# A change to a kernel

A Trainium2 kernel in Tile. Each change is traced through the code before it is run; then its result is given, and at the end why.

## The reference

~~~python
import numpy as np
import jax
import jax.numpy as jnp
def _softmax(x, axis=-1):
    return jax.nn.softmax(x, axis=axis)
def _gelu(x):
    return jax.nn.gelu(x, approximate=True)
def _silu(x):
    return jax.nn.silu(x)
def _sigmoid(x):
    return jax.nn.sigmoid(x)
def _layernorm(x, axis=-1, eps=1e-5):
    m = jnp.mean(x, axis=axis, keepdims=True)
    v = jnp.var(x, axis=axis, keepdims=True)
    return (x - m) / jnp.sqrt(v + eps)
def _scatter_add(tgt, idx, src, axis=0):
    return tgt.at[idx].add(src)
def _segment_sum(src, seg, n):
    return jax.ops.segment_sum(src, seg, n)
kernel_name = 'mk_adj_preln_d2_adj_256_83421f'
def setup_inputs(seed: int = 0):
    np.random.seed(seed)
    _w = jnp.asarray
    def _rec_inputs():
        import jax
        import jax.numpy as jnp
        _gk = jax.random.key(seed)
        x = -0.0005207 + 1.001 * jax.random.normal(jax.random.fold_in(_gk, 1), (8, 2048, 256), jnp.float32)
        _a = jax.random.bernoulli(jax.random.fold_in(_gk, 2), 0.015625, (2048, 2048))
        _a = jnp.logical_or(_a, jnp.swapaxes(_a, -1, -2))
        _a = jnp.logical_or(_a, jnp.eye(2048, dtype=bool))
        adj = _a.astype(jnp.int32)
        return x, adj
    x, adj = _rec_inputs()
    def _L0_gnn_setup():
        import jax, jax.numpy as jnp
        import numpy as np
        import math
        CHUNK = 256
        NUM_HEADS = 4
        EPS = 1e-05
        key = jax.random.key(seed)
        ks = jax.random.split(key, 12)
        B, N, F = (4, 2048, 256)
        x = jax.random.normal(ks[0], (B, N, F), dtype=jnp.float32)
        adj_matrix = jax.random.randint(ks[1], (N, N), 0, 2, dtype=jnp.int32)
        s = 1.0 / math.sqrt(F)
        Wq = jax.random.normal(ks[2], (F, F), dtype=jnp.float32) * s
        bq = jnp.zeros((F,), dtype=jnp.float32)
        Wk = jax.random.normal(ks[3], (F, F), dtype=jnp.float32) * s
        bk = jnp.zeros((F,), dtype=jnp.float32)
        Wv = jax.random.normal(ks[4], (F, F), dtype=jnp.float32) * s
        bv = jnp.zeros((F,), dtype=jnp.float32)
        Wo = jax.random.normal(ks[5], (F, F), dtype=jnp.float32) * s
        bo = jnp.zeros((F,), dtype=jnp.float32)
        gamma = jnp.ones((F,), dtype=jnp.float32)
        beta = jnp.zeros((F,), dtype=jnp.float32)
        return {'x': x, 'adj_matrix': adj_matrix, 'Wq': Wq, 'bq': bq, 'Wk': Wk, 'bk': bk, 'Wv': Wv, 'bv': bv, 'Wo': Wo, 'bo': bo, 'gamma': gamma, 'beta': beta}
    _L0_gnn_all = _L0_gnn_setup()
    _L0_gnn_in = {k: v for k, v in _L0_gnn_all.items() if k in ('Wq', 'bq', 'Wk', 'bk', 'Wv', 'bv', 'Wo', 'bo', 'gamma', 'beta', )}
    del _L0_gnn_all
    def _L1_gnn_setup():
        import jax, jax.numpy as jnp
        import numpy as np
        IN_DIM = 256
        OUT_DIM = 64
        NUM_HEADS = 4
        ALPHA = 0.2
        NEG_INF = -9000000000000000.0
        key = jax.random.key(seed)
        k1, k2, k3, k4 = jax.random.split(key, 4)
        B, N = (4, 2048)
        h = jax.random.normal(k1, (B, N, IN_DIM), dtype=jnp.float32)
        adj = jax.random.randint(k2, (N, N), 0, 2, dtype=jnp.int32)
        W = jax.random.normal(k3, (IN_DIM, NUM_HEADS * OUT_DIM), dtype=jnp.float32) * (1.0 / np.sqrt(IN_DIM))
        a = jax.random.normal(k4, (2 * OUT_DIM,), dtype=jnp.float32) * (1.0 / np.sqrt(2 * OUT_DIM))
        return {'h': h, 'adj': adj, 'W': W, 'a': a}
    _L1_gnn_all = _L1_gnn_setup()
    _L1_gnn_in = {k: v for k, v in _L1_gnn_all.items() if k in ('W', 'a', )}
    del _L1_gnn_all
    return {
        "x": x,
        "adj": adj,
        "L0_gnn_Wq": _L0_gnn_in["Wq"],
        "L0_gnn_bq": _L0_gnn_in["bq"],
        "L0_gnn_Wk": _L0_gnn_in["Wk"],
        "L0_gnn_bk": _L0_gnn_in["bk"],
        "L0_gnn_Wv": _L0_gnn_in["Wv"],
        "L0_gnn_bv": _L0_gnn_in["bv"],
        "L0_gnn_Wo": _L0_gnn_in["Wo"],
        "L0_gnn_bo": _L0_gnn_in["bo"],
        "L0_gnn_gamma": _L0_gnn_in["gamma"],
        "L0_gnn_beta": _L0_gnn_in["beta"],
        "L1_gnn_W": _L1_gnn_in["W"],
        "L1_gnn_a": _L1_gnn_in["a"],
    }
def reference(x, adj, L0_gnn_Wq, L0_gnn_bq, L0_gnn_Wk, L0_gnn_bk, L0_gnn_Wv, L0_gnn_bv, L0_gnn_Wo, L0_gnn_bo, L0_gnn_gamma, L0_gnn_beta, L1_gnn_W, L1_gnn_a):
    import jax
    import jax.numpy as jnp
    def _L0_gnn_ref(x, adj_matrix, Wq, bq, Wk, bk, Wv, bv, Wo, bo, gamma, beta):
        import jax, jax.numpy as jnp
        import numpy as np
        import math
        CHUNK = 256
        NUM_HEADS = 4
        EPS = 1e-05
        B, N, Fin = x.shape
        H = NUM_HEADS
        Dout = Wq.shape[0]
        Dh = Dout // H
        Nc = N // CHUNK
        q = (x @ Wq.T + bq).reshape(B, N, H, Dh).transpose(0, 2, 1, 3)
        k = (x @ Wk.T + bk).reshape(B, N, H, Dh).transpose(0, 2, 1, 3)
        v = (x @ Wv.T + bv).reshape(B, N, H, Dh).transpose(0, 2, 1, 3)
        kc = k.reshape(B, H, Nc, CHUNK, Dh)
        vc = v.reshape(B, H, Nc, CHUNK, Dh)
        scores = jnp.einsum('bhnd,bhjcd->bhnjc', q, kc) / jnp.sqrt(jnp.asarray(Dh, dtype=q.dtype))
        scores = jnp.clip(scores, -10.0, 10.0)
        mask = adj_matrix.reshape(N, Nc, CHUNK)[None, None]
        scores = jnp.where(mask == 0, jnp.asarray(-10.0, scores.dtype), scores)
        attn = jax.nn.softmax(scores, axis=-1)
        ctx = jnp.einsum('bhnjc,bhjcd->bhnd', attn, vc)
        ctx = ctx.transpose(0, 2, 1, 3).reshape(B, N, Dout)
        out = ctx @ Wo.T + bo
        out = out + x
        mu = jnp.mean(out, axis=-1, keepdims=True)
        var = jnp.mean(jnp.square(out - mu), axis=-1, keepdims=True)
        out = (out - mu) * jax.lax.rsqrt(var + EPS) * gamma + beta
        return out
    def _L1_gnn_ref(h, adj, W, a):
        import jax, jax.numpy as jnp
        import numpy as np
        IN_DIM = 256
        OUT_DIM = 64
        NUM_HEADS = 4
        ALPHA = 0.2
        NEG_INF = -9000000000000000.0
        B, N, _ = h.shape
        H, D = (NUM_HEADS, OUT_DIM)
        q = (h @ W).reshape(B, N, H, D)
        a_src, a_dst = (a[:D], a[D:])
        e_src = jnp.einsum('bnhd,d->bnh', q, a_src)
        e_dst = jnp.einsum('bnhd,d->bnh', q, a_dst)
        e = e_src[:, :, None, :] + e_dst[:, None, :, :]
        e = jnp.where(e >= 0, e, ALPHA * e)
        mask = (adj > 0)[None, :, :, None]
        e = jnp.where(mask, e, NEG_INF)
        attn = jax.nn.softmax(e, axis=2)
        h_prime = jnp.einsum('bijh,bjhd->bihd', attn, q)
        return jax.nn.elu(h_prime.reshape(B, N, H * D))
    h = jnp.maximum(_layernorm(x, axis=-1), 0.0)
    x = x + _L0_gnn_ref(h, adj, L0_gnn_Wq, L0_gnn_bq, L0_gnn_Wk, L0_gnn_bk, L0_gnn_Wv, L0_gnn_bv, L0_gnn_Wo, L0_gnn_bo, L0_gnn_gamma, L0_gnn_beta)
    h = jnp.maximum(_layernorm(x, axis=-1), 0.0)
    x = x + _L1_gnn_ref(h, adj, L1_gnn_W, L1_gnn_a)
    return x
_drawn_inputs = setup_inputs
def setup_inputs(seed=0):
    import zlib
    import numpy as np
    out = dict(_drawn_inputs(seed))
    spreads = {'L0_gnn_bq': (0.0, 0.8),
     'L0_gnn_bk': (0.0, 0.8),
     'L0_gnn_bv': (0.0, 0.1),
     'L0_gnn_bo': (0.0, 0.401),
     'L0_gnn_gamma': (1.0, 0.2),
     'L0_gnn_beta': (0.0, 0.1)}
    factors = {'L1_gnn_a': 4.396}
    for name, (base, spread) in spreads.items():
        noise = np.random.default_rng([zlib.crc32(name.encode()), seed]).standard_normal(out[name].shape)
        drawn = base * np.exp(spread * noise) if base else spread * noise
        out[name] = jnp.asarray(drawn.astype(out[name].dtype))
    for name, factor in factors.items():
        out[name] = (out[name] * factor).astype(out[name].dtype)
    return out
~~~

## The kernel

This version passes the check below. Parts that the changes do not touch are left out, as marked.

~~~python
from contextlib import ExitStack
import concourse.bass as bass
import concourse.tile as tile
from concourse import mybir
from concourse.masks import make_identity
from concourse._compat import with_exitstack
F32 = mybir.dt.float32
BF16 = mybir.dt.bfloat16
I32 = mybir.dt.int32
FP8 = mybir.dt.float8e5
AF = mybir.ActivationFunctionType
ALU = mybir.AluOpType
PSUM = bass.MemoryType.PSUM
P = 128
EPS = 1e-5
GONE = -float(2**53)
NEG_MAX = -3.0e38
EDGE = 80.0
FULL = 57344.0
SHIFT = 30.0
def bcast(ap, axis, n):
    ap = ap.unsqueeze(axis)
    shape = list(ap.shape)
    shape[axis] = n
    return ap.broadcast_to(shape)
def mean_rstd(nc, small, mv, n, tag):
    rstd = small.tile([P, n], F32, tag=tag, name=tag)
    nc.vector.tensor_scalar(rstd, mv[:, :, 1], EPS, None, ALU.add)
    nc.scalar.activation(rstd, rstd, AF.Sqrt)
    nc.vector.reciprocal(rstd, rstd)
    return rstd
def row_stats(nc, small, mv, row):
    st = small.tile([P, 6], F32, tag="st", name="st")
    nc.vector.bn_stats(st, row)
    nc.vector.bn_aggr(mv, st)
@with_exitstack
def gnn_layer(ctx, tc, x, adj, Wq, bq, Wk, bk, Wv, bv, Wo, bo, gamma, beta, x1, ident, dram):
    nc = tc.nc
    B, N, F = x.shape
    H = 4
    DH = F // H
    QB = 512
    NQB = N // QB
    NKT = N // P
    NCH = N // 256
    NT = QB // P
    FC = F // P
    const = ctx.enter_context(tc.tile_pool(name="g_const", bufs=1))
    rows = ctx.enter_context(tc.tile_pool(name="g_rows", bufs=6))
    work = ctx.enter_context(tc.tile_pool(name="g_work", bufs=2))
    small = ctx.enter_context(tc.tile_pool(name="g_small", bufs=4))
    ps_big = ctx.enter_context(tc.tile_pool(name="g_ps_big", bufs=2, space=PSUM))
    ps_one = ctx.enter_context(tc.tile_pool(name="g_ps_one", bufs=1, space=PSUM))
    def aux(dtype=F32):
        n = 512 if dtype == F32 else 1024
        return ps_one.tile([P, n], dtype, tag="aux", name="aux")
    ctx.enter_context(tc.manual_schedule())
    identb = const.tile([P, P], BF16, tag="identb", name="identb")
    nc.vector.tensor_copy(identb, ident)
    ones = const.tile([P, 32], F32, tag="ones", name="ones")
    nc.vector.memset(ones, 1.0)
    ones3 = const.tile([3, P], BF16, tag="ones3", name="ones3")
    nc.vector.memset(ones3, 1.0)
    def load_x(b, blk):
        xb = rows.tile([P, NT, F], F32, tag="x", name="x", bufs=3)
        nc.sync.dma_start(
            xb, x[b, blk * QB : (blk + 1) * QB, :].rearrange("(t p) f -> p t f", p=P)
        )
        return xb
    stats = {}
    def ahead(b):
        coming = load_x(b, 0)
        for blk in range(NQB):
            xb = coming
            if blk + 1 < NQB:
                coming = load_x(b, blk + 1)
            yield xb
    def statistics(b):
        mv = small.tile([P, NKT, 2], F32, tag="mv", name="mv", bufs=2)
        for blk, xb in enumerate(ahead(b)):
            if blk == 0:
                yield True
            for t in range(NT):
                row_stats(nc, small, mv[:, blk * NT + t, :], xb[:, t, :])
                if t % 2:
                    yield True
        rstd = small.tile([P, NKT], F32, tag="rstd", name="rstd", bufs=3)
        nc.vector.tensor_scalar(rstd, mv[:, :, 1], EPS, None, ALU.add)
        nc.scalar.activation(rstd, rstd, AF.Sqrt)
        yield True
        nc.vector.reciprocal(rstd, rstd)
        off = small.tile([P, NKT], F32, tag="off", name="off", bufs=3)
        nc.vector.scalar_tensor_tensor(off, mv[:, :, 0], -1.0, rstd, ALU.mult, ALU.mult)
        stats[b] = rstd, off
    wT = {}
    for name, w in (("q", Wq), ("k", Wk), ("v", Wv), ("o", Wo)):
        raw = work.tile([P, FC, F], F32, tag="o", name="w_raw")
        nc.sync.dma_start(raw, w.rearrange("(c p) f -> p c f", p=P))
        if name == "o":
            got = work.tile([P, FC, F], F32, tag="o", name="w_halves")
            for oc in range(FC):
                nc.vector.tensor_copy(
                    got[:, oc, :].rearrange("p (s h d) -> p h s d", s=2, h=H),
                    raw[:, oc, :].rearrange("p (h s d) -> p h s d", s=2, h=H),
                )
            raw = got
        ps = aux().rearrange("p (c f) -> p c f", c=2)
        for oc in range(FC):
# ... lines 109 to 112 left out
        wT[name] = const.tile([P, FC, F], F32, tag=f"w{name}", name=f"w{name}")
        nc.scalar.copy(wT[name], ps)
    bcol = {}
    for name, v in (("q", bq), ("k", bk)):
        bcol[name] = const.tile([P, FC], F32, tag=f"b{name}", name=f"b{name}")
        nc.sync.dma_start(bcol[name], v.rearrange("(c p) -> p c", p=P))
    brow = {}
    for name, v in (("v", bv), ("gamma", gamma), ("beta", beta)):
        brow[name] = const.tile([P, F], F32, tag=f"r{name}", name=f"r{name}")
        nc.sync.dma_start(brow[name], v.partition_broadcast(P))
    rest = work.tile([1, F], F32, tag="o", name="bo")
    nc.sync.dma_start(rest, bo.unsqueeze(0))
    bo_parts = work.tile([1, 3, F], BF16, tag="o", name="bo_parts")
# ... lines 126 to 129 left out
    bo3 = const.tile([3, F], BF16, tag="bo3", name="bo3")
    nc.sync.dma_start(bo3, bo_parts)
    limit = [
        const.tile([P, NKT, QB], FP8, tag=f"limit{qb}", name=f"limit{qb}") for qb in range(NQB)
    ]
    made = []
    def make_limit(qb):
        def load(t, half):
            q0 = qb * QB + t * P
            a = rows.tile([P, 1024], I32, tag="E", name="adj_in", bufs=8)
            nc.sync.dma_start(a, adj[q0 : q0 + P, half * 1024 : (half + 1) * 1024])
            return a
        parts = [(t, half) for t in range(NT) for half in range(2)]
        coming = load(*parts[0])
        yield True
        for k, (t, half) in enumerate(parts):
            a = coming
            if k + 1 < len(parts):
                coming = load(*parts[k + 1])
            m = work.tile([P, 1024], BF16, tag="o", name="mask_in")
            nc.vector.tensor_scalar(m, a, 0.0, 2.0 * EDGE, ALU.not_equal, ALU.mult)
            ps = aux(BF16).rearrange("p (k q) -> p k q", q=P)
            for j in range(8):
                nc.tensor.transpose(ps[:, j, :], m[:, j * P : (j + 1) * P], identb)
            nc.scalar.activation(
                limit[qb][:, half * 8 : (half + 1) * 8, t * P : (t + 1) * P],
                ps, AF.Copy, bias=-EDGE, saturate=False,
            )
            if k + 1 == len(parts):
                made.append(qb)
            yield
    def project(b, qs, ks, vs):
        rstd, off = stats[b]
        def normal(blk, xb, two):
            hs = []
            for t in (2 * two, 2 * two + 1):
                n = blk * NT + t
                h = work.tile([P, F], F32, tag="h", name="h", bufs=4)
                nc.scalar.activation(
                    h, xb[:, t, :], AF.Relu, scale=rstd[:, n : n + 1], bias=off[:, n : n + 1]
                )
                hs.append(h)
            return hs
        for blk, xb in enumerate(ahead(b)):
            while b and here[0] < (b - 1) * NQB * NCH + (NCH, 2 * NCH, 3 * NCH + 2, 4 * NCH - 1)[blk]:
                yield False
            if blk == 0:
                yield True
            hs = normal(blk, xb, 0)
            yield True
            hT = work.tile([P, FC, QB], F32, tag="hT", name="hT", bufs=1)
            for two in range(NT // 2):
                ps = aux().rearrange("p (t c r) -> p c t r", t=2, c=FC)
                for u in range(2):
# ... lines 184 to 187 left out
                nc.scalar.copy(
                    hT[:, :, two * 256 : (two + 1) * 256].rearrange("p c (t r) -> p c t r", t=2), ps
                )
                if two == 0:
                    hs = normal(blk, xb, 1)
                yield
            for name, to in (("q", qs), ("k", ks)):
                r = rows.tile(
                    [P, FC, QB], F32, tag=name, name=f"{name}T", bufs=4 if name == "q" else 6
                )
                for oc in range(FC):
# ... lines 199 to 207 left out
                    nc.scalar.activation(
                        r[:, oc, :], ps, AF.Identity, bias=bcol[name][:, oc : oc + 1]
                    )
                    if oc == FC - 1:
                        to.append(r)
                    yield
            r = rows.tile([P, NT, F], F32, tag="v", name="v")
            for two in range(NT // 2):
                ps = aux().rearrange("p (t f) -> p t f", t=2)
                for u in range(2):
                    t = 2 * two + u
                    for ic in range(FC):
                        nc.tensor.matmul(
# ... lines 221 to 226 left out
                nc.vector.tensor_tensor(
                    r[:, 2 * two : 2 * two + 2, :], ps, bcast(brow["v"], 1, 2), ALU.add
                )
                if two == 1:
                    vs.append(r)
                yield
    def scores(qb, kt, hp, qs, ks):
        ps = ps_big.tile([P, 2, QB], F32, tag="big", name="big")
        for hh in range(2):
            own = slice(hh * DH, (hh + 1) * DH)
            nc.tensor.matmul(
                ps[:, hh, :],
                ks[kt // NT][own, hp, (kt % NT) * P : (kt % NT + 1) * P],
                qs[qb][own, hp, :],
                start=True,
                stop=True,
            )
        e = rows.tile([P, 2, QB], F32, tag="E", name="E", bufs=8)
        nc.vector.scalar_tensor_tensor(
            e, ps, -EDGE, bcast(limit[qb][:, kt, :], 1, 2), ALU.max, ALU.min
        )
        nc.scalar.activation(e, e, AF.Exp, scale=0.125)
        return e
    def weigh(kt, es, vs, both, first):
        for part in range(2):
            for h in range(H):
                mine = slice(h * DH + 32 * part, h * DH + 32 * part + 32)
                nc.tensor.matmul(
                    both[32 * h : 32 * h + 32, part, :],
                    vs[kt // NT][:, kt % NT, mine],
                    es[h // 2][:, h % 2, :],
                    start=first,
                    stop=not first,
                )
    def add_up(es, sums):
        for h in range(H):
            nc.tensor.matmul(
                sums[32 * h : 32 * h + 32, :], ones, es[h // 2][:, h % 2, :], start=True, stop=True
            )
    def evacuate(both, sums):
        c = work.tile([P, 2, QB], F32, tag="c", name="c", bufs=3)
        nc.scalar.copy(c, both)
        s = work.tile([P, QB], F32, tag="s", name="s", bufs=1)
        nc.scalar.copy(s, sums)
        got = small.tile([P, 16], F32, tag="sum", name="sum")
        nc.sync.dma_start(got, s[0:P:32, :].rearrange("h (j i) -> h j i", i=16))
        return c, got
    def invert(got):
        nc.vector.reciprocal(got, got)
        held = dram.tile([H, QB], F32, tag="inv", name="inv", bufs=3)
        nc.sync.dma_start(held.rearrange("h (j i) -> (h j) i", i=16), got)
        return held
    def spread(held):
        r = work.tile([P, QB], F32, tag="r", name="r")
        for h in range(H):
            nc.sync.dma_start(r[32 * h : 32 * h + 32, :], held[h, :].partition_broadcast(32))
        return r
    def accumulate(acc, c, r, first):
        nc.vector.tensor_tensor(acc if first else c, c, bcast(r, 1, 2), ALU.mult)
        if not first:
            nc.gpsimd.tensor_tensor(acc, acc, c, ALU.add)
    def finish(b, qb, acc):
        rstd, off = stats[b]
        xb = load_x(b, qb)
        yield True
        o = work.tile([P, NT, F], F32, tag="o", name="o")
        mv2 = small.tile([P, NT, 2], F32, tag="mv2", name="mv2", bufs=2)
        def residual(two):
            for t in (2 * two, 2 * two + 1):
                n = qb * NT + t
                nc.scalar.activation(
                    o[:, t, :], xb[:, t, :], AF.Relu, scale=rstd[:, n : n + 1], bias=off[:, n : n + 1]
                )
        residual(0)
        yield True
        for two in range(NT // 2):
            ps = aux().rearrange("p (t f) -> p t f", t=2)
            for u in range(2):
                t = 2 * two + u
                for part in range(2):
                    nc.tensor.matmul(
                        ps[:, u, :],
                        acc[:, part, t * P : (t + 1) * P],
                        wT["o"][:, part, :],
                        start=(part == 0),
                        stop=False,
                    )
                nc.tensor.matmul(ps[:, u, :], ones3, bo3, start=False, stop=True)
            mine = o[:, 2 * two : 2 * two + 2, :]
            nc.vector.tensor_tensor(mine, mine, ps, ALU.add)
            if two == 0:
                residual(1)
            yield
            for u in range(2):
                t = 2 * two + u
                row_stats(nc, small, mv2[:, t, :], o[:, t, :])
            if two == 0:
                yield True
        rstd2 = small.tile([P, NT], F32, tag="rstd2", name="rstd2")
        nc.vector.tensor_scalar(rstd2, mv2[:, :, 1], EPS, None, ALU.add)
        nc.scalar.activation(rstd2, rstd2, AF.Sqrt)
        yield True
        nc.vector.reciprocal(rstd2, rstd2)
        for t in range(NT):
            nc.vector.tensor_scalar(
                o[:, t, :], o[:, t, :], mv2[:, t, 0:1], rstd2[:, t : t + 1],
                ALU.subtract, ALU.mult,
            )
        nc.gpsimd.tensor_tensor(o, o, bcast(brow["gamma"], 1, NT), ALU.mult)
        nc.gpsimd.tensor_tensor(o, o, bcast(brow["beta"], 1, NT), ALU.add)
        nc.gpsimd.tensor_tensor(o, o, xb, ALU.add)
        nc.gpsimd.dma_start(
            x1[b][qb * QB : (qb + 1) * QB, :].rearrange("(t p) f -> p t f", p=P), o
        )
        yield True
    aside = []
    here = [0]
    def advance(light=True):
        for steps_of in list(aside):
            got = next(steps_of, aside)
            if got is None or got and not light:
                return True
            if got is True:
                return advance(False) or True
            if got is aside:
                aside.remove(steps_of)
        return False
    def drain(until=lambda: False):
        while not until() and advance():
            pass
    qkv = {}
    def batch(b):
        yield from statistics(b)
        qkv[b] = ([], [], [])
        yield from project(b, *qkv[b])
    steps = [(b, qb, c) for b in range(B) for qb in range(NQB) for c in range(NCH)]
    aside.append(make_limit(0))
    drain()
    aside.append(batch(0))
    accs = {}
    def prepared(step):
        b, qb, c = step
        drain(lambda: qb in made and b in qkv and len(qkv[b][1]) > c // 2)
        qs, ks, _ = qkv[b]
        tiles = []
        for kt in (2 * c, 2 * c + 1):
            tiles.append([scores(qb, kt, hp, qs, ks) for hp in range(2)])
            if len(tiles) < 2:
                yield tiles[0]
        for hp in range(2):
            both = work.tile([P, 2, QB], F32, tag=f"add{hp}", name=f"add{hp}", bufs=1)
            nc.gpsimd.tensor_tensor(both, tiles[0][hp], tiles[1][hp], ALU.add)
            tiles.append(both)
        yield tiles[1]
        yield tiles[2:]
    ready = list(prepared(steps[0]))
    evacuated, inverted, spread_out = [], None, []
    for n in range(len(steps) + 2):
        coming = prepared(steps[n + 1]) if n + 1 < len(steps) else iter(())
        following = []
        here[0] = n
        if n < len(steps):
            b, qb, c = steps[n]
            if b == 0 and c == 0 and qb + 1 < NQB:
                aside.append(make_limit(qb + 1))
            if (qb, c) == (0, 2) and b + 1 < B:
                aside.append(batch(b + 1))
            drain(lambda: len(qkv[b][2]) > c // 2)
            both = ps_one.tile([P, 2, QB], F32, tag="both", name="both")
            sums = ps_one.tile([P, QB], F32, tag="sums", name="sums")
        for k in range(2):
            following += [e for e in (next(coming, None),) if e]
            if n < len(steps):
                weigh(2 * c + k, ready[k], qkv[b][2], both, k == 0)
                if k == 1:
                    add_up(ready[2], sums)
            if k == 1:
                taken = spread_out.pop() if spread_out else None
                if evacuated:
                    step, chunk, got = evacuated.pop()
                    inverted = step, chunk, invert(got)
                if taken:
                    (b0, qb0, c0), chunk, r = taken
                    if c0 == 0:
                        accs[qb0] = work.tile([P, 2, QB], F32, tag="acc", name="acc")
                    accumulate(accs[qb0], chunk, r, c0 == 0)
                    if c0 == NCH - 1:
                        aside.insert(0, finish(b0, qb0, accs[qb0]))
                if n < len(steps):
                    evacuated.append((steps[n], *evacuate(both, sums)))
                if inverted:
                    spread_out.append((*inverted[:2], spread(inverted[2])))
                    inverted = None
            advance()
        ready = following + list(coming)
    drain()
@with_exitstack
def gat_fast(ctx, tc, x1, adj, W, a, out, ident, dram, verdict):
    nc = tc.nc
    B, N, F = out.shape
    H = 4
    D = F // H
    BLK = 512
    NB = N // BLK
    NT = BLK // P
    NI = N // P
    FC = F // P
    const = ctx.enter_context(tc.tile_pool(name="f_const", bufs=1))
    rows = ctx.enter_context(tc.tile_pool(name="f_rows", bufs=6))
    work = ctx.enter_context(tc.tile_pool(name="f_work", bufs=2))
    small = ctx.enter_context(tc.tile_pool(name="f_small", bufs=2))
    ps_ctx = ctx.enter_context(tc.tile_pool(name="f_ps_ctx", bufs=1, space=PSUM))
    ps_pj = ctx.enter_context(tc.tile_pool(name="f_ps_pj", bufs=1, space=PSUM))
    def pj(dtype=F32):
        return ps_pj.tile([P, 1024 if dtype == F32 else 2048], dtype, tag="pj", name="pj")
    identb = const.tile([P, P], BF16, tag="identb", name="identb")
    nc.vector.tensor_copy(identb, ident)
    ones = const.tile([P, 32], F32, tag="ones", name="ones")
    nc.vector.memset(ones, 1.0)
    worst = const.tile([P, 2], F32, tag="worst", name="worst")
    nc.vector.memset(worst, 0.0)
    mask = const.tile([P, NI, N], FP8, tag="mask", name="mask")
    for i in range(NI):
        raw = rows.tile([P, N], I32, tag="e", name="adj_in")
        nc.sync.dma_start(raw, adj[i * P : (i + 1) * P, :])
        m = work.tile([P, N], BF16, tag="z", name="mask_in", bufs=1)
        nc.vector.tensor_scalar(m, raw, 0.0, None, ALU.is_gt)
        ps = pj(BF16).rearrange("p (k q) -> p k q", q=P)
        for k in range(NI):
            nc.tensor.transpose(ps[:, k, :], m[:, k * P : (k + 1) * P], identb)
        nc.scalar.activation(mask[:, :, i * P : (i + 1) * P], ps, AF.Copy, scale=FULL, saturate=False)
    w_sb = const.tile([P, FC, F], F32, tag="w", name="w")
    nc.sync.dma_start(w_sb, W.rearrange("(c p) f -> p c f", p=P))
    a_sb = const.tile([P, 2, D], F32, tag="a", name="a")
    nc.sync.dma_start(a_sb, a.rearrange("(s d) -> s d", s=2).partition_broadcast(P))
    wa = const.tile([P, FC, 64], F32, tag="wa", name="wa")
    nc.vector.memset(wa, 0.0)
    for ic in range(FC):
        for s in range(2):
            prod = small.tile([P, H, D], F32, tag="prod", name="prod")
            nc.vector.tensor_tensor(
                prod, w_sb[:, ic, :].rearrange("p (h d) -> p h d", h=H), bcast(a_sb[:, s, :], 1, H), ALU.mult
            )
            nc.vector.tensor_reduce(
                wa[:, ic, 32 * s : 32 * s + H], prod, mybir.AxisListType.X, ALU.add
            )
    def load_x(b):
        xs = []
        for blk in range(NB):
            xb = rows.tile([P, NT, F], F32, tag="x", name="x", bufs=4)
            nc.sync.dma_start(
                xb, x1[b][blk * BLK : (blk + 1) * BLK, :].rearrange("(t p) f -> p t f", p=P)
            )
            xs.append(xb)
        return xs
    def stats(xs):
        mv = small.tile([P, NI, 2], F32, tag="mv", name="mv")
        for n in range(NI):
            row_stats(nc, small, mv[:, n, :], xs[n // NT][:, n % NT, :])
        return mv, mean_rstd(nc, small, mv, NI, "rstd")
    def turn(blk, xs, mv, rstd):
        ps = pj().rearrange("p (c f) -> p c f", c=2)
        for t in range(NT):
            n = blk * NT + t
            h = work.tile([P, F], F32, tag="h", name="h")
            nc.vector.tensor_scalar(
                h, xs[blk][:, t, :], mv[:, n, 0:1], rstd[:, n : n + 1], ALU.subtract, ALU.mult
            )
            for c in range(FC):
# ... lines 496 to 498 left out
        hT = work.tile([P, FC, BLK], F32, tag="hT", name="hT", bufs=1)
        nc.scalar.activation(hT, ps, AF.Relu)
        return hT
    def queries(hT):
# ... lines 503 to 512 left out
        qn = rows.tile([P, NT, F], F32, tag="qn", name="qn", bufs=8)
        nc.scalar.copy(qn, ps)
        return qn
    def terms(blk, hT, er):
        ps = pj()[:64, :BLK]
        for ic in range(FC):
            nc.tensor.matmul(
                ps, wa[:, ic, :], hT[:, ic, :], start=(ic == 0), stop=(ic == FC - 1)
            )
        nc.vector.tensor_copy(er[:, blk * BLK : (blk + 1) * BLK], ps)
    def spread(b, er):
        nc.vector.tensor_reduce(er[:, N : N + 1], er[:, :N], mybir.AxisListType.X, ALU.max)
        nc.vector.tensor_reduce(er[:, N + 1 : N + 2], er[:, :N], mybir.AxisListType.X, ALU.min)
        held = dram.tile([2 * H, N + 2], F32, tag=f"er{b}", name=f"er{b}")
        nc.sync.dma_start(held[:H, :], er[:H, :])
        nc.sync.dma_start(held[H:, :], er[32 : 32 + H, :])
        gm = small.tile([P, 2 * H, 2], F32, tag="gm", name="gm")
# ... lines 530 to 533 left out
        off = small.tile([P, H], F32, tag="off", name="off")
        nc.vector.tensor_scalar(off, gm[:, H:, 0], -0.2, -SHIFT, ALU.mult, ALU.add)
        up = small.tile([P, 2, H], F32, tag="up", name="up")
        nc.vector.tensor_tensor(up[:, 0, :], gm[:, :H, 0], gm[:, H:, 0], ALU.add)
        nc.vector.tensor_tensor(up[:, 1, :], gm[:, H:, 0], gm[:, H:, 1], ALU.subtract)
        nc.vector.tensor_scalar(up[:, 1, :], up[:, 1, :], 0.25, None, ALU.mult)
        most = small.tile([P, 1], F32, tag="most", name="most")
        nc.vector.tensor_reduce(most, up, mybir.AxisListType.XY, ALU.max)
        nc.vector.tensor_tensor(worst[:, 0:1], worst[:, 0:1], most, ALU.max)
        up_col = small.tile([P, NI, H], F32, tag="up_col", name="up_col")
        low_col = small.tile([P, NI, H], F32, tag="low_col", name="low_col")
        nc.vector.tensor_tensor(up_col, ps[:, :, 32 : 32 + H], bcast(off, 1, NI), ALU.add)
        nc.vector.scalar_tensor_tensor(
            low_col, ps[:, :, 32 : 32 + H], 0.2, bcast(off, 1, NI), ALU.mult, ALU.add
        )
        nc.scalar.activation(low_col, low_col, AF.Exp)
        return held, up_col, low_col
    def sources(held, hp):
        es = []
        for hh in range(2):
            e = rows.tile([P, N], F32, tag="es", name="es", bufs=4)
            nc.sync.dma_start(e, held[2 * hp + hh, :N].partition_broadcast(P))
            es.append(e)
        return es
    def weights(jt, hp, es, up_col, low_col):
        got = []
        for hh in range(2):
            h = 2 * hp + hh
            e = rows.tile([P, N], F32, tag="e", name="e")
            nc.scalar.activation(e, es[hh], AF.Exp, scale=0.8, bias=up_col[:, jt, h : h + 1])
            nc.vector.scalar_tensor_tensor(
                e, e, low_col[:, jt, h : h + 1], mask[:, jt, :], ALU.max, ALU.min
            )
            got.append(e)
        return got
    def weigh(jt, hp, es, qn, acc, den):
        first, last = jt == 0, jt == NI - 1
# ... lines 571 to 589 left out
    def evacuate(acc, den):
        cT = work.tile([P, NB, BLK], F32, tag="cT", name="cT", bufs=1)
        dT = work.tile([P, 2, BLK], F32, tag="dT", name="dT", bufs=1)
        for blk in range(NB):
            nc.scalar.copy(cT[:, blk, :], acc[:, blk, :])
        for s in range(2):
            nc.vector.tensor_copy(dT[:, s, :], den[:, s, :])
        return cT, dT
    def inverse(dT):
# ... lines 599 to 604 left out
        r = small.tile([P, NI, 2], F32, tag="r", name="r")
# ... lines 606 to 611 left out
        most = small.tile([P, 1], F32, tag="most", name="most_r")
# ... lines 613 to 615 left out
    def half(to, blk, hp):
        mine = to[blk * BLK : (blk + 1) * BLK, hp * P : (hp + 1) * P]
        return mine.rearrange("(t p) f -> p t f", p=P)
    def finish(b, hp, two, cT, r):
        ps = pj().rearrange("p (n f) -> p n f", f=P)
        for n in range(8):
            nc.tensor.transpose(
                ps[:, n, :], cT[:, 2 * two + n // NT, (n % NT) * P : (n % NT + 1) * P], ident
            )
        xh = []
        for k in range(2):
            xh.append(work.tile([P, NT, P], F32, tag="xh", name="xh"))
            nc.sync.dma_start(xh[k], half(x1[b], 2 * two + k, hp))
        z = work.tile([P, 8, P], F32, tag="z", name="z", bufs=1)
        nc.vector.tensor_tensor(
            z.rearrange("p n (h d) -> p (n h) d", h=2),
            ps.rearrange("p n (h d) -> p (n h) d", h=2),
            bcast(r[:, 8 * two : 8 * two + 8, :].rearrange("p n h -> p (n h)"), 2, D),
            ALU.mult,
        )
        low = work.tile([P, 8, P], F32, tag="low", name="low", bufs=1)
        nc.scalar.activation(low, z, AF.Relu, scale=-1.0)
        nc.scalar.activation(low, low, AF.Exp, scale=-1.0)
        nc.vector.scalar_tensor_tensor(z, z, 0.0, low, ALU.max, ALU.add)
        for k in range(2):
            nc.vector.scalar_tensor_tensor(
                xh[k], z[:, k * NT : (k + 1) * NT, :], -1.0, xh[k], ALU.add, ALU.add
            )
            nc.sync.dma_start(half(out[b], 2 * two + k, hp), xh[k])
    def preparation(b, got):
        xs = load_x(b)
        mv, rstd = stats(xs)
        er = work.tile([64, N + 2], F32, tag="er", name="er", bufs=1)
        qn = []
        for blk in range(NB):
            hT = turn(blk, xs, mv, rstd)
            yield
            qn.append(queries(hT))
            yield
            terms(blk, hT, er)
            yield
        held, up_col, low_col = spread(b, er)
        got.append((qn, held, up_col, low_col))
        yield
    def ending(b, hp, acc, den):
        cT, dT = evacuate(acc, den)
        yield
        r = inverse(dT)
        yield
        for two in range(2):
            finish(b, hp, two, cT, r)
            yield
    got = []
    for _ in preparation(0, got):
        pass
    qn, held, up_col, low_col = got.pop()
    es = {0: sources(held, 0)}
    ready = weights(0, 0, es[0], up_col, low_col)
    end = iter(())
    for b in range(B):
        prepare = iter(())
        for hp in range(2):
            acc = ps_ctx.tile([P, NB, BLK], F32, tag="acc", name="acc")
            den = ps_ctx.tile([P, 2, BLK], F32, tag="den", name="den")
            for jt in range(NI):
                now = ready
                if hp == 0 and jt == 4:
                    es[1] = sources(held, 1)
                if hp == 0 and jt == 5 and b + 1 < B:
                    prepare = preparation(b + 1, got)
                if jt + 1 < NI:
                    ready = weights(jt + 1, hp, es[hp], up_col, low_col)
                elif hp == 0:
                    ready = weights(0, 1, es[1], up_col, low_col)
                else:
                    for _ in prepare:
                        pass
                    if got:
                        after = got.pop()
                        es = {0: sources(after[1], 0)}
                        ready = weights(0, 0, es[0], after[2], after[3])
                if next(end, end) is end:
                    next(prepare, None)
                weigh(jt, hp, now, qn, acc, den)
            for _ in end:
# ... lines 701 to 707 left out
    bad = small.tile([P, 2], F32, tag="bad", name="bad")
    nc.vector.tensor_scalar(bad[:, 0:1], worst[:, 0:1], 50.0, None, ALU.is_gt)
    nc.vector.tensor_scalar(bad[:, 1:2], worst[:, 1:2], 1e35, None, ALU.is_gt)
    ps = pj()
    nc.tensor.matmul(ps[:1, :2], ones[:, 0:1], bad, start=True, stop=True)
    total = small.tile([1, 1], F32, tag="total", name="total")
    nc.vector.tensor_reduce(total, ps[:1, :2], mybir.AxisListType.X, ALU.add)
    nc.vector.tensor_scalar(verdict, total, 0.0, None, ALU.is_gt)
@with_exitstack
def gat_layer(ctx, tc, x1, adj, W, a, out, ident):
    nc = tc.nc
    B, N, F = out.shape
    H = 4
    D = F // H
    BLK = 512
    NB = N // BLK
    NT = BLK // P
    NI = N // P
    FC = F // P
    const = ctx.enter_context(tc.tile_pool(name="a_const", bufs=1))
    rows = ctx.enter_context(tc.tile_pool(name="a_rows", bufs=5))
    wide = ctx.enter_context(tc.tile_pool(name="a_wide", bufs=3))
    work = ctx.enter_context(tc.tile_pool(name="a_work", bufs=2))
    small = ctx.enter_context(tc.tile_pool(name="a_small", bufs=4))
    ps_big = ctx.enter_context(tc.tile_pool(name="a_ps_big", bufs=2, space=PSUM))
    ps_pj = ctx.enter_context(tc.tile_pool(name="a_ps_pj", bufs=1, space=PSUM))
    ps_o = ctx.enter_context(tc.tile_pool(name="a_ps_o", bufs=2, space=PSUM))
    def load_x(b, blk):
        xb = rows.tile([P, NT, F], F32, tag="x", name="x")
        nc.sync.dma_start(
            xb, x1[b][blk * BLK : (blk + 1) * BLK, :].rearrange("(t p) f -> p t f", p=P)
        )
        return xb
    first = [load_x(0, blk) for blk in range(NB)]
    w_sb = const.tile([P, FC, F], F32, tag="w", name="w")
    nc.sync.dma_start(w_sb, W.rearrange("(c p) f -> p c f", p=P))
    a_src = const.tile([P, 2], F32, tag="a_src", name="a_src")
    nc.vector.memset(a_src, 0.0)
    a_col = const.tile([P, 1], F32, tag="a_col", name="a_col")
# ... lines 747 to 750 left out
    a_dst = const.tile([P, P], F32, tag="a_dst", name="a_dst")
    nc.vector.tensor_copy(a_dst, a_col.broadcast_to([P, P]))
    mask = []
    for i in range(NI):
        raw = wide.tile([P, N], I32, tag="wide", name="adj_in")
        nc.sync.dma_start(raw, adj[i * P : (i + 1) * P, :])
        m = const.tile([P, N], BF16, tag=f"mask{i}", name=f"mask{i}")
        nc.vector.tensor_scalar(m, raw, 0.0, GONE, ALU.is_le, ALU.mult)
        mask.append(m)
    def pj():
        return ps_pj.tile([P, 1024], F32, tag="pj", name="pj")
    def project(xb):
        mv = small.tile([P, NT, 2], F32, tag="mv", name="mv", bufs=2)
        for t in range(NT):
            row_stats(nc, small, mv[:, t, :], xb[:, t, :])
        rstd = mean_rstd(nc, small, mv, NT, "rstd")
        ps = pj().rearrange("p (c f) -> p c f", c=2)
        for t in range(NT):
            h = work.tile([P, F], F32, tag="h", name="h")
            nc.vector.tensor_scalar(h, xb[:, t, :], mv[:, t, 0:1], 0.0, ALU.subtract, ALU.max)
            nc.scalar.activation(h, h, AF.Copy, scale=rstd[:, t : t + 1])
            for c in range(FC):
                nc.tensor.transpose(
                    ps[:, c, t * P : (t + 1) * P], h[:, c * P : (c + 1) * P], ident
                )
        hT = work.tile([P, FC, BLK], F32, tag="hT", name="hT", bufs=1)
# ... lines 777 to 787 left out
        qn = rows.tile([P, NT, F], F32, tag="qn", name="qn", bufs=7)
# ... lines 789 to 799 left out
        qT = rows.tile([P, FC, BLK], F32, tag="qT", name="qT", bufs=4)
        nc.scalar.copy(qT, ps)
        ps = pj()[:, : NT * H].rearrange("p (t h) -> p t h", h=H)
        for t in range(NT):
            for oc in range(FC):
                nc.tensor.matmul(
                    ps[:, t, 2 * oc : 2 * oc + 2],
                    qT[:, oc, t * P : (t + 1) * P],
                    a_src,
                    start=True,
                    stop=True,
                )
        es = small.tile([P, NT, H], F32, tag="es", name="es", bufs=8)
        nc.vector.tensor_scalar(es, ps, 0.8, None, ALU.mult)
        return xb, qn, qT, es
    def destinations(h, blocks):
        own = slice((h % 2) * D, (h % 2 + 1) * D)
        ed = work.tile([P, N], F32, tag="ed", name="ed")
        ed02 = work.tile([P, N], F32, tag="ed02", name="ed02")
        for two in range(NB // 2):
            ps = pj()
            for k in range(2):
                nc.tensor.matmul(
                    ps[:, k * BLK : (k + 1) * BLK],
                    a_dst[own, :],
                    blocks[2 * two + k][2][own, h // 2, :],
                    start=True,
                    stop=True,
                )
            cols = slice(two * 1024, (two + 1) * 1024)
            nc.vector.tensor_copy(ed[:, cols], ps)
            nc.scalar.activation(ed02[:, cols], ps, AF.Copy, scale=0.2)
        return ed, ed02
    def attend(h, i, ed, ed02, blocks):
        es = blocks[i // NT][3]
        e = wide.tile([P, N], F32, tag="wide", name="e")
        nc.vector.scalar_tensor_tensor(
            e, ed, es[:, i % NT, h : h + 1], ed02, ALU.add, ALU.max
        )
        top = small.tile([P, 1], F32, tag="top", name="top")
        nc.vector.tensor_tensor_reduce(
            e, e, mask[i], 1.0, NEG_MAX, ALU.add, ALU.max, top
        )
        nc.vector.tensor_scalar(top, top, -1.0, None, ALU.mult)
        return e, top
    def exponentials(e, top):
        den = small.tile([P, 1], F32, tag="den", name="den")
        nc.scalar.activation(e, e, AF.Exp, bias=top, accum_out=den)
        return den
    def turn(e):
        eT = []
        for half in range(2):
            ps = ps_big.tile([P, 8, P], F32, tag="eT", name="eT_ps")
            for k in range(8):
                j = half * 8 + k
                nc.tensor.transpose(ps[:, k, :], e[:, j * P : (j + 1) * P], ident)
            t = wide.tile([P, 8, P], F32, tag="eT", name="eT")
            nc.scalar.copy(t, ps)
            eT.append(t)
        return eT
    def weigh(h, eT, blocks):
        ps = ps_o.tile([P, D], F32, tag="o", name="o_ps")
        for j in range(NI):
            nc.tensor.matmul(
                ps,
                eT[j // 8][:, j % 8, :],
                blocks[j // NT][1][:, j % NT, h * D : (h + 1) * D],
                start=(j == 0),
                stop=(j == NI - 1),
            )
        return ps
    def finish(b, h, i, ps, den, blocks):
        r = small.tile([P, 1], F32, tag="r", name="r")
        nc.vector.reciprocal(r, den)
        lo = small.tile([P, D], F32, tag="lo", name="lo", bufs=2)
        hi = small.tile([P, D], F32, tag="hi", name="hi", bufs=2)
        nc.vector.tensor_scalar(lo, ps, r, 0.0, ALU.mult, ALU.min)
        nc.vector.tensor_scalar(hi, ps, r, 0.0, ALU.mult, ALU.max)
        nc.scalar.activation(lo, lo, AF.Exp)
        nc.gpsimd.tensor_scalar(lo, lo, -1.0, None, ALU.add)
        nc.gpsimd.tensor_tensor(hi, hi, lo, ALU.add)
        xb = blocks[i // NT][0]
        mine = xb[:, i % NT, h * D : (h + 1) * D]
        nc.gpsimd.tensor_tensor(mine, mine, hi, ALU.add)
        if h == H - 1 and i % NT == NT - 1:
            blk = i // NT
            nc.gpsimd.dma_start(
                out[b, blk * BLK : (blk + 1) * BLK, :].rearrange("(t p) f -> p t f", p=P), xb
            )
    blocks = [project(xb) for xb in first]
    steps = [(h, i) for h in range(H) for i in range(NI)]
# ... lines 891 to 921 left out
):
    nc = tc.nc
    B, N, F = x.shape
    const = ctx.enter_context(tc.tile_pool(name="const", bufs=1))
    dram = ctx.enter_context(tc.tile_pool(name="dram", bufs=1, space=bass.MemoryType.DRAM))
    ident = const.tile([P, P], F32, tag="ident", name="ident")
    make_identity(nc, ident)
    x1 = [dram.tile([N, F], F32, tag=f"x1_{b}", name=f"x1_{b}") for b in range(B)]
    gnn_layer(tc, x, adj, Wq, bq, Wk, bk, Wv, bv, Wo, bo, gamma, beta, x1, ident, dram)
    verdict = const.tile([1, 1], I32, tag="verdict", name="verdict")
# ... lines 932 to 934 left out
_INS = [
# ... lines 936 to 938 left out
_OUTS = [((8, 2048, 256), "float32")]
def kernel(**inputs):
# ... lines 941 to 947 left out
    for name in _INS:
        v = _np.ascontiguousarray(inputs[name])
        arrays[f"in_{name}_dram"] = v
        args.append(
            nc.dram_tensor(
# ... lines 953 to 955 left out
    for i, (shape, dtype) in enumerate(_OUTS):
        dt = _mybir.dt.from_np(_np.dtype(dtype))
        args.append(nc.dram_tensor(f"out_{i}_dram", shape, dt, kind="ExternalOutput").ap())
# ... lines 959 to 961 left out
    got = tuple(r.results[0][f"out_{i}_dram"] for i in range(len(_OUTS)))
    return got[0]
~~~

## The check

Each version is built for the chip and then run in the instruction-level simulator with its race detector on. The run must end, and the outputs must be finite and agree with the reference within bounds. A version can fail by a data race, a semaphore race, a deadlock, NaN or inf, wrong values, a read of memory that it has not written, or a refusal by the build. The simulator fills memory that was never written with NaN and refuses most reads of bytes that still belong to an earlier tile. Tile gives a tile its slot at its first write; tiles of one tag take their slots in the order in which the code first writes them, while other ready work may be reordered; a deadlock over slots is found when the kernel is built.

## Change 1, to the kernel above

~~~diff
--- before.py
+++ after.py
@@ -61,6 +61,8 @@
     nc.vector.memset(ones, 1.0)
     ones3 = const.tile([3, P], BF16, tag="ones3", name="ones3")
     nc.vector.memset(ones3, 1.0)
+    eps = const.tile([P, 1], F32, tag="eps", name="eps")
+    nc.vector.memset(eps, EPS)
     def load_x(b, blk):
         xb = rows.tile([P, NT, F], F32, tag="x", name="x", bufs=3)
         nc.sync.dma_start(
@@ -80,18 +82,21 @@
         for blk, xb in enumerate(ahead(b)):
             if blk == 0:
                 yield True
+                yield True
             for t in range(NT):
                 row_stats(nc, small, mv[:, blk * NT + t, :], xb[:, t, :])
                 if t % 2:
                     yield True
         rstd = small.tile([P, NKT], F32, tag="rstd", name="rstd", bufs=3)
-        nc.vector.tensor_scalar(rstd, mv[:, :, 1], EPS, None, ALU.add)
-        nc.scalar.activation(rstd, rstd, AF.Sqrt)
+        off = small.tile([P, NKT], F32, tag="off", name="off", bufs=3)
+        nc.scalar.activation(rstd, mv[:, :, 1], AF.Sqrt, bias=eps)
+        nc.scalar.activation(off, mv[:, :, 0], AF.Copy, scale=-1.0)
         yield True
         nc.vector.reciprocal(rstd, rstd)
-        off = small.tile([P, NKT], F32, tag="off", name="off", bufs=3)
-        nc.vector.scalar_tensor_tensor(off, mv[:, :, 0], -1.0, rstd, ALU.mult, ALU.mult)
+        nc.gpsimd.tensor_tensor(off, off, rstd, ALU.mult)
         stats[b] = rstd, off
+        yield True
+        yield True
     wT = {}
     for name, w in (("q", Wq), ("k", Wk), ("v", Wv), ("o", Wo)):
         raw = work.tile([P, FC, F], F32, tag="o", name="w_raw")
@@ -141,7 +146,7 @@
             return a
         parts = [(t, half) for t in range(NT) for half in range(2)]
         coming = load(*parts[0])
-        yield True
+        yield
         for k, (t, half) in enumerate(parts):
             a = coming
             if k + 1 < len(parts):
@@ -174,6 +179,7 @@
             while b and here[0] < (b - 1) * NQB * NCH + (NCH, 2 * NCH, 3 * NCH + 2, 4 * NCH - 1)[blk]:
                 yield False
             if blk == 0:
+                yield True
                 yield True
             hs = normal(blk, xb, 0)
             yield True
@@ -288,7 +294,9 @@
     def finish(b, qb, acc):
         rstd, off = stats[b]
         xb = load_x(b, qb)
-        yield True
+        n = here[0]
+        while here[0] < n + 1:
+            yield False
         o = work.tile([P, NT, F], F32, tag="o", name="o")
         mv2 = small.tile([P, NT, 2], F32, tag="mv2", name="mv2", bufs=2)
         def residual(two):
@@ -298,7 +306,8 @@
                     o[:, t, :], xb[:, t, :], AF.Relu, scale=rstd[:, n : n + 1], bias=off[:, n : n + 1]
                 )
         residual(0)
-        yield True
+        while here[0] < n + 2:
+            yield False
         for two in range(NT // 2):
             ps = aux().rearrange("p (t f) -> p t f", t=2)
             for u in range(2):
@@ -320,20 +329,19 @@
             for u in range(2):
                 t = 2 * two + u
                 row_stats(nc, small, mv2[:, t, :], o[:, t, :])
-            if two == 0:
-                yield True
         rstd2 = small.tile([P, NT], F32, tag="rstd2", name="rstd2")
-        nc.vector.tensor_scalar(rstd2, mv2[:, :, 1], EPS, None, ALU.add)
-        nc.scalar.activation(rstd2, rstd2, AF.Sqrt)
+        nc.scalar.activation(rstd2, mv2[:, :, 1], AF.Sqrt, bias=eps)
         yield True
         nc.vector.reciprocal(rstd2, rstd2)
         for t in range(NT):
-            nc.vector.tensor_scalar(
+            nc.gpsimd.tensor_scalar(
                 o[:, t, :], o[:, t, :], mv2[:, t, 0:1], rstd2[:, t : t + 1],
                 ALU.subtract, ALU.mult,
             )
         nc.gpsimd.tensor_tensor(o, o, bcast(brow["gamma"], 1, NT), ALU.mult)
+        yield True
         nc.gpsimd.tensor_tensor(o, o, bcast(brow["beta"], 1, NT), ALU.add)
+        yield True
         nc.gpsimd.tensor_tensor(o, o, xb, ALU.add)
         nc.gpsimd.dma_start(
             x1[b][qb * QB : (qb + 1) * QB, :].rearrange("(t p) f -> p t f", p=P), o
@@ -341,16 +349,16 @@
         yield True
     aside = []
     here = [0]
-    def advance(light=True):
+    def advance():
+        moved = False
         for steps_of in list(aside):
             got = next(steps_of, aside)
-            if got is None or got and not light:
-                return True
-            if got is True:
-                return advance(False) or True
             if got is aside:
                 aside.remove(steps_of)
-        return False
+            moved = moved or got is not False
+            if got is None:
+                break
+        return moved
     def drain(until=lambda: False):
         while not until() and advance():
             pass
~~~

### Trace

1. The diff in order.
 - `eps`: new [P,1] F32 tile in `g_const`, own tag, filled by a Vector memset.
 - `statistics`: one more `yield True` after the first loads. `off` (`g_small`, bufs=3) is now first written by ScalarE, `rstd` by a ScalarE Sqrt with `bias=eps`, and the product moves to GpSimd. Two more yields follow.
 - `make_limit`: its first yield becomes None.
 - `project`: one more `yield True` at block 0.
 - `finish`: the first two yields become loops on `here[0]`. One yield goes, Sqrt takes `bias=eps`, normalisation moves to GpSimd, and two yields are added.
 - `advance`: loses `light`, steps every generator until one yields None, and returns whether any result was not False.

2. `eps`: is it written before use? `nc.vector.memset(eps, EPS)` stands before any generator starts, and Tile supplies the cross-engine wait. ScalarE accepts a [128,1] pointer bias, as the Trainium skill's ScalarE page states. The tile adds 32 bytes per partition. Closed.

3. `statistics` values: `rstd` = sqrt(var + eps), then its reciprocal. `off` = -mean from `AF.Copy, scale=-1.0`, then `nc.gpsimd.tensor_tensor(off, off, rstd, ALU.mult)`, giving -mean*rstd as before. All operands are [128,16] in SBUF, which GpSimd may access. `stats[b] = rstd, off` comes before the last yields, and `yield from project` only follows them. The order is kept.

4. `finish` operands: `nc.gpsimd.tensor_scalar` reads `o`, `mv2[:, t, 0:1]` and `rstd2[:, t:t+1]`, all SBUF. The PSUM reader, `tensor_tensor(mine, mine, ps, ALU.add)`, stays on VectorE. `rstd2` is written in full by the Sqrt before the reciprocal. Does `n = here[0]` disturb `residual`? That function assigns its own local `n = qb * NT + t`, so the indices stay 0..15.

5. Slots of tag "x" (bufs=3): can the longer life of `finish`'s `xb` block a load? Take the finish inserted at n=33, k=1. It loads F. At (34,0) batch(2) starts and loads S0 and S1. `project(1)` block 3 was unlocked at 31, and its last `normal` read follows two of its own resumptions, so its tile should be free by then. S2 is loaded only after the four `row_stats` of S0 have been issued; live are F and S1, so S0's slot serves. S3 comes after S1's readers in the same way. During project there are two x tiles plus F, three in all. No cycle appears in this trip.

6. Life of a finish in mid-run: started at (s,1); (s+1,0) runs `residual(0)`; (s+1,1) gives False; (s+2,0) and (s+2,1) issue the two halves of matmuls; (s+3,0) Sqrt; (s+3,1) gamma; (s+4,0) beta; (s+4,1) the store. The next finish is inserted eight steps later, so `o`, `xb` and `acc` (bufs=2) do not pile up. `make_limit`'s `m` tiles share tag "o" and rotate through the remaining slot, each with its transposes issued in the same resumption.

7. The new `advance` with `drain(until)`: can a drain stop before its condition because all results are False? For b=1, `project` yields False until `here[0]` is 8, 16, 26, 31. The first need is `prepared((1,0,0))`, run at n=31, where `here[0] = n` was already set; all four gates are open. Later needs of batch 1 are at n>31. For b=0 the gate is skipped by `while b and`. A waiting finish at the head yields False, but the loop goes on to the batch, whose True or None makes `moved` true. These drains reach their conditions.

8. The starting drain: `make_limit(0)` yields only None, and each makes `moved` true (`got is not False`). On exhaustion `got is aside` removes it, then the empty list returns False. Mask block 0 is complete.

9. The last drain: who raises `here[0]` for the last finish? `steps` has 8*4*8 = 256 entries and the loop runs n = 0..257. Step 255 is evacuated at n=255, inverted and spread at n=256, taken at n=257, k=1. There c0 = 7 = NCH-1, so `aside.insert(0, finish(7, 3, accs[3]))` runs. The `advance()` that follows starts it: `n = here[0]` = 257, `load_x(7, 3)` is issued, and `while here[0] < n + 1: yield False` yields False.

10. The loop has now ended and the final `drain()` calls `advance()` with `here[0]` still 257. Only `here[0] = n` inside the loop ever changes it. 257 < 258 holds, so the finish yields False again. Earlier finishes are done: finish(7,2) was inserted at n=249 and ends near 253. So `aside` holds only this generator, `moved` remains False, and `while not until() and advance()` exits. The old `yield True` had no such dependence on the counter, so the old drain ran it to its end.

11. What is lost: everything after the first yield of finish(7,3), among it the only store for `x1[7][1536:2048, :]`. `x1` is a set of DRAM tiles made by `dram.tile([N, F], ...)`; the other three stores cover rows 0..1535 of `x1[7]`. No printed line writes the remaining 512 rows.

12. Who reads them? `gat_fast.load_x(7)` at blk=3 does `nc.sync.dma_start(xb, x1[b][blk * BLK : ...])`, then `row_stats` takes those values. `finish` there also loads `half(x1[b], ...)`. The memory was never written and the simulator holds NaN in it. That is independent of schedule, since the store is not in the program at all. Parts of `adj_preln_kernel`, `queries`, `spread`, `turn` and `weigh` are left out, but they cannot restore the missing store inside `gnn_layer`.

13. Weighing: the operand moves and the extra yields close. The certain fault is that the last finish is abandoned, because its gate waits for a step count that the final drain never advances. It should be met first as a read of the unwritten rows 1536..2047 of `x1[7]`. NaN in the statistics and the output would be the same fault seen later. No slot cycle was found in the trips traced, so no build deadlock is expected to come before it.

Verdict before the run: it reads memory that it has not written, or goes out of bounds (chance of passing: 3 in 100).

### Result

The version produced NaN or inf.

~~~text
NonfiniteError: x1_7_72 has 131072 nan elements, 100%
~~~

## Trying a fix

Steps 9 to 12 found this fault: `finish(7, 3, ...)` waits on a counter fixed at 257. The 131072 NaN elements of `x1_7_72` equal 512 x 256, its missing store. The closing drain must raise `here[0]`; doing so there leaves the mid-run gates unchanged.

~~~diff
--- before.py
+++ after.py
@@ -428,5 +428,7 @@
             advance()
         ready = following + list(coming)
-    drain()
+    while aside:
+        here[0] += 1
+        advance()
 @with_exitstack
 def gat_fast(ctx, tc, x1, adj, W, a, out, ident, dram, verdict):
~~~

Raising the counter to 258 releases `residual(0)` and to 259 the matmuls; the remaining yields then run to the store and the generator is removed, so the loop ends. No tile is added. New are only the last finish's requests for `o`, `mv2`, `aux` and `rstd2` slots, whose earlier users are already issued. A wrong value hidden by the NaN remains possible but unlikely, as the moved arithmetic is equal. Chance of passing: 92 in 100.

The patched version passed the check.

The pass confirms that the last `finish` now reaches its store and the check found no second fault behind the NaN; the patched version was not run on a chip. The list of new slot requests above left out the `st` tiles of `row_stats`; their earlier users are already issued too. The patch cures the fault, adds no order inside the main loop and gives up no part of the change. Its `while aside:` relies on every generator ending once `here[0]` is high enough. The two waits in `finish` could have been bounded instead.

## Why change 1 failed

The deciding rule comes from the code: a gated generator is drained to its end only while something can still open its gate. The NaN fill is the simulator's. A chip (not run) would be harmed too, because the failing program holds no store for those rows and the next layer would use whatever DRAM held.

The trace in hindsight. The forecast of a failure was right, and so was its cause. Steps 9 to 11 decided it. Step 13 also named the right place, "a read of the unwritten rows" of `x1[7]`. Only the class in the verdict line missed: the run reports the fill in those rows as a NaN failure, not as a read of unwritten memory. Step 6 writes "`o`, `xb` and `acc` (bufs=2)", yet `xb` has `bufs=3`; only the other two have 2. Step 5 lets `batch(2)` start at (34,0), where it is only appended: block 3 of `project(1)`, gated until 31, still yields None there, so `advance` breaks before it reaches `batch(2)`, which starts some trips later. The step's finding of no cycle does not depend on that time. Step 12 names left-out parts, but the fault does not rest on them. The patched version's pass settles step 5's doubt over slots of tag "x" for the build. The trace named no second fault, and the run showed none.

To carry over. When a generator's plain yields become waits on a loop counter, check the instances started in the loop's last trips, as many trips as the waits span: either something must still raise the counter past their gates before or during the final drain, or the waits must be bounded by the counter's last value.
